# Order and timing of the small parameter loads and DRAM filler stores in the planned preparation of the second layer's attention weights

A Trainium2 kernel in Tile, reviewed for correctness before it was run.

## The reference

~~~python
import numpy as np
import jax
import jax.numpy as jnp
def _softmax(x, axis=-1):
    return jax.nn.softmax(x, axis=axis)
def _gelu(x):
    return jax.nn.gelu(x, approximate=True)
def _silu(x):
    return jax.nn.silu(x)
def _sigmoid(x):
    return jax.nn.sigmoid(x)
def _layernorm(x, axis=-1, eps=1e-05):
    m = jnp.mean(x, axis=axis, keepdims=True)
    v = jnp.var(x, axis=axis, keepdims=True)
    return (x - m) / jnp.sqrt(v + eps)
def _scatter_add(tgt, idx, src, axis=0):
    return tgt.at[idx].add(src)
def _segment_sum(src, seg, n):
    return jax.ops.segment_sum(src, seg, n)
kernel_name = 'mk_seq_postln_d2_jaxref_r4_2f2ebc'
def setup_inputs(seed: int=0):
    np.random.seed(seed)
    _w = jnp.asarray
    def _L0_attn_setup():
        import jax, jax.numpy as jnp
        import numpy as np
        B, T, C, NH = (8, 256, 256, 16)
        HD = C // NH
        EPS = 1e-05
        def _decay_mask(nh, t, dtype):
            gamma = 1.0 - 2.0 ** (-5.0 - jnp.arange(nh, dtype=jnp.float32))
            idx = jnp.arange(t)
            diff = idx[:, None] - idx[None, :]
            mask = diff >= 0
            pow_ = gamma[:, None, None] ** jnp.where(mask, diff, 0).astype(jnp.float32)
            return (jnp.where(mask[None], pow_, 0.0).astype(dtype), gamma.astype(dtype))
        def _reference_tuple_inner(x, past_kv, W_qkv, gn_weight, gn_bias):
            b, t, c = x.shape
            nh = gn_weight.shape[0]
            hd = c // nh
            qkv = x @ W_qkv
            q, k, v = jnp.split(qkv, 3, axis=2)
            split_heads = lambda u: u.reshape(b, t, nh, hd).transpose(0, 2, 1, 3)
            q, k, v = (split_heads(q), split_heads(k), split_heads(v))
            decay, gamma = _decay_mask(nh, t, x.dtype)
            ret = jnp.einsum('bhtd,bhsd->bhts', q, k) * decay
            inner = jnp.einsum('bhts,bhsd->bhtd', ret, v)
            inner_decay = float(nh * hd)
            cross = jnp.einsum('bhtd,hde->bhte', q, past_kv) * inner_decay
            r = inner + cross
            current_kv = gamma[:, None, None] * past_kv + jnp.einsum('bhtd,bhte->bhde', k, v)
            current_kv = current_kv.mean(axis=0)
            y = r.transpose(0, 1, 3, 2)
            mu = y.mean(axis=(1, 2, 3), keepdims=True)
            var = y.var(axis=(1, 2, 3), keepdims=True)
            yn = (y - mu) * jax.lax.rsqrt(var + EPS)
            yn = yn * gn_weight[None, :, None, None] + gn_bias[None, :, None, None]
            out = yn.transpose(0, 3, 1, 2).reshape(b, t, c)
            return (out, current_kv)
        key = jax.random.key(seed)
        k1, k2, k3 = jax.random.split(key, 3)
        x = jax.random.normal(k1, (B, T, C), dtype=jnp.float32)
        past_kv = jax.random.normal(k2, (NH, HD, HD), dtype=jnp.float32) * 0.1
        W_qkv = jax.random.normal(k3, (C, 3 * C), dtype=jnp.float32) * 0.02
        gn_weight = jnp.ones((NH,), dtype=jnp.float32)
        gn_bias = jnp.zeros((NH,), dtype=jnp.float32)
        return {'x': x, 'past_kv': past_kv, 'W_qkv': W_qkv, 'gn_weight': gn_weight, 'gn_bias': gn_bias}
    _L0_attn_in = _L0_attn_setup()
    def _L0_ffn_setup():
        import jax, jax.numpy as jnp
        import numpy as np
        EPS = 1e-06
        LN_EPS = 1e-05
        def _absmean_core(W):
            gamma = jnp.mean(jnp.abs(W)) + EPS
            Ws = W / gamma
            Wq = jnp.sign(Ws) * jnp.minimum(jnp.round(jnp.abs(Ws)), 1.0)
            return (Wq, gamma)
        @jax.custom_vjp
        def absmean(W):
            return _absmean_core(W)[0]
        def _absmean_fwd(W):
            Wq, gamma = _absmean_core(W)
            return (Wq, gamma)
        def _absmean_bwd(gamma, g):
            return (g / gamma,)
        absmean.defvjp(_absmean_fwd, _absmean_bwd)
        def layernorm(x, w, b, eps=LN_EPS):
            mu = jnp.mean(x, axis=-1, keepdims=True)
            var = jnp.mean((x - mu) ** 2, axis=-1, keepdims=True)
            return (x - mu) * jax.lax.rsqrt(var + eps) * w + b
        key = jax.random.key(seed)
        k1, k2, k3 = jax.random.split(key, 3)
        d, h = (256, 1024)
        B, T = (8, 512)
        return {'x': jax.random.normal(k1, (B, T, d), jnp.float32), 'W_fc': jax.random.normal(k2, (h, d), jnp.float32), 'ln_w': jnp.ones((h,), jnp.float32), 'ln_b': jnp.zeros((h,), jnp.float32), 'W_proj': jax.random.normal(k3, (d, h), jnp.float32)}
    _L0_ffn_in = _L0_ffn_setup()
    def _L1_attn_setup():
        import jax, jax.numpy as jnp
        import numpy as np
        EPS = float(np.finfo(np.float32).eps)
        B, S, F_, E, H = (8, 1024, 256, 256, 16)
        HD = E // H
        LAYER = 1
        LAMBDA_INIT = 0.8 - 0.6 * float(np.exp(-0.3 * (LAYER - 1)))
        SCALE = 1.0 / float(np.sqrt(E // 2))
        def _rms(x, g):
            return x * jax.lax.rsqrt(jnp.mean(x * x, axis=-1, keepdims=True) + EPS) * g
        key = jax.random.key(seed)
        ks = jax.random.split(key, 7)
        x = jax.random.normal(ks[0], (B, S, F_), jnp.float32)
        s = 0.02
        Wq = jax.random.normal(ks[1], (E, F_), jnp.float32) * s
        Wk = jax.random.normal(ks[2], (E, F_), jnp.float32) * s
        Wv = jax.random.normal(ks[3], (E, F_), jnp.float32) * s
        W1 = jax.random.normal(ks[4], (E, E), jnp.float32) * s
        W2 = jax.random.normal(ks[5], (E, E), jnp.float32) * s
        lambda_params = jnp.full((4,), 0.8, jnp.float32)
        g1 = jnp.ones((F_,), jnp.float32)
        g2 = jnp.ones((HD,), jnp.float32)
        g3 = jnp.ones((E,), jnp.float32)
        return dict(x=x, Wq=Wq, Wk=Wk, Wv=Wv, lambda_params=lambda_params, g1=g1, g2=g2, g3=g3, W1=W1, W2=W2)
    _L1_attn_in = _L1_attn_setup()
    def _L1_ffn_setup():
        import jax, jax.numpy as jnp
        import numpy as np
        NUM_GROUPS = 2
        EXPERT_CAPACITY = 160
        NUM_SELECTED = 2
        key = jax.random.key(seed)
        k1, k2, k3, k4 = jax.random.split(key, 4)
        B, S, H, E, F = (4, 512, 256, 8, 1024)
        return {'input_emb': jax.random.normal(k1, (B, S, H), dtype=jnp.float32), 'w_router': jax.random.normal(k2, (H, E), dtype=jnp.float32) * 0.02, 'wi': jax.random.normal(k3, (E, H, F), dtype=jnp.float32) * 0.02, 'wo': jax.random.normal(k4, (E, F, H), dtype=jnp.float32) * 0.02}
    _L1_ffn_in = _L1_ffn_setup()
    _d = {'L0_attn_x': _L0_attn_in['x'], 'L0_attn_past_kv': _L0_attn_in['past_kv'], 'L0_attn_W_qkv': _L0_attn_in['W_qkv'], 'L0_attn_gn_weight': _L0_attn_in['gn_weight'], 'L0_attn_gn_bias': _L0_attn_in['gn_bias'], 'L0_ffn_W_fc': _L0_ffn_in['W_fc'], 'L0_ffn_ln_w': _L0_ffn_in['ln_w'], 'L0_ffn_ln_b': _L0_ffn_in['ln_b'], 'L0_ffn_W_proj': _L0_ffn_in['W_proj'], 'L1_attn_Wq': _L1_attn_in['Wq'], 'L1_attn_Wk': _L1_attn_in['Wk'], 'L1_attn_Wv': _L1_attn_in['Wv'], 'L1_attn_lambda_params': _L1_attn_in['lambda_params'], 'L1_attn_g1': _L1_attn_in['g1'], 'L1_attn_g2': _L1_attn_in['g2'], 'L1_attn_g3': _L1_attn_in['g3'], 'L1_attn_W1': _L1_attn_in['W1'], 'L1_attn_W2': _L1_attn_in['W2'], 'L1_ffn_w_router': _L1_ffn_in['w_router'], 'L1_ffn_wi': _L1_ffn_in['wi'], 'L1_ffn_wo': _L1_ffn_in['wo']}
    _x0 = _d['L0_attn_x']
    _d['L0_attn_x'] = jax.random.normal(jax.random.fold_in(jax.random.key(seed), 1), (8, 512, 256), dtype=_x0.dtype)
    del _x0
    return _d
def reference(L0_attn_x, L0_attn_past_kv, L0_attn_W_qkv, L0_attn_gn_weight, L0_attn_gn_bias, L0_ffn_W_fc, L0_ffn_ln_w, L0_ffn_ln_b, L0_ffn_W_proj, L1_attn_Wq, L1_attn_Wk, L1_attn_Wv, L1_attn_lambda_params, L1_attn_g1, L1_attn_g2, L1_attn_g3, L1_attn_W1, L1_attn_W2, L1_ffn_w_router, L1_ffn_wi, L1_ffn_wo):
    def _L0_attn_ref(x, past_kv, W_qkv, gn_weight, gn_bias):
        import jax, jax.numpy as jnp
        import numpy as np
        B, T, C, NH = (8, 256, 256, 16)
        HD = C // NH
        EPS = 1e-05
        def _decay_mask(nh, t, dtype):
            gamma = 1.0 - 2.0 ** (-5.0 - jnp.arange(nh, dtype=jnp.float32))
            idx = jnp.arange(t)
            diff = idx[:, None] - idx[None, :]
            mask = diff >= 0
            pow_ = gamma[:, None, None] ** jnp.where(mask, diff, 0).astype(jnp.float32)
            return (jnp.where(mask[None], pow_, 0.0).astype(dtype), gamma.astype(dtype))
        def _reference_tuple_inner(x, past_kv, W_qkv, gn_weight, gn_bias):
            b, t, c = x.shape
            nh = gn_weight.shape[0]
            hd = c // nh
            qkv = x @ W_qkv
            q, k, v = jnp.split(qkv, 3, axis=2)
            split_heads = lambda u: u.reshape(b, t, nh, hd).transpose(0, 2, 1, 3)
            q, k, v = (split_heads(q), split_heads(k), split_heads(v))
            decay, gamma = _decay_mask(nh, t, x.dtype)
            ret = jnp.einsum('bhtd,bhsd->bhts', q, k) * decay
            inner = jnp.einsum('bhts,bhsd->bhtd', ret, v)
            inner_decay = float(nh * hd)
            cross = jnp.einsum('bhtd,hde->bhte', q, past_kv) * inner_decay
            r = inner + cross
            current_kv = gamma[:, None, None] * past_kv + jnp.einsum('bhtd,bhte->bhde', k, v)
            current_kv = current_kv.mean(axis=0)
            y = r.transpose(0, 1, 3, 2)
            mu = y.mean(axis=(1, 2, 3), keepdims=True)
            var = y.var(axis=(1, 2, 3), keepdims=True)
            yn = (y - mu) * jax.lax.rsqrt(var + EPS)
            yn = yn * gn_weight[None, :, None, None] + gn_bias[None, :, None, None]
            out = yn.transpose(0, 3, 1, 2).reshape(b, t, c)
            return (out, current_kv)
        return _reference_tuple_inner(x, past_kv, W_qkv, gn_weight, gn_bias)[0]
    def _L0_ffn_ref(x, W_fc, ln_w, ln_b, W_proj):
        import jax, jax.numpy as jnp
        import numpy as np
        EPS = 1e-06
        LN_EPS = 1e-05
        def _absmean_core(W):
            gamma = jnp.mean(jnp.abs(W)) + EPS
            Ws = W / gamma
            Wq = jnp.sign(Ws) * jnp.minimum(jnp.round(jnp.abs(Ws)), 1.0)
            return (Wq, gamma)
        @jax.custom_vjp
        def absmean(W):
            return _absmean_core(W)[0]
        def _absmean_fwd(W):
            Wq, gamma = _absmean_core(W)
            return (Wq, gamma)
        def _absmean_bwd(gamma, g):
            return (g / gamma,)
        absmean.defvjp(_absmean_fwd, _absmean_bwd)
        def layernorm(x, w, b, eps=LN_EPS):
            mu = jnp.mean(x, axis=-1, keepdims=True)
            var = jnp.mean((x - mu) ** 2, axis=-1, keepdims=True)
            return (x - mu) * jax.lax.rsqrt(var + eps) * w + b
        h = jnp.einsum('btd,hd->bth', x, absmean(W_fc))
        h = jax.nn.gelu(h, approximate=False)
        h = layernorm(h, ln_w, ln_b)
        return jnp.einsum('bth,dh->btd', h, absmean(W_proj))
    def _L1_attn_ref(x, Wq, Wk, Wv, lambda_params, g1, g2, g3, W1, W2):
        import jax, jax.numpy as jnp
        import numpy as np
        EPS = float(np.finfo(np.float32).eps)
        B, S, F_, E, H = (8, 1024, 256, 256, 16)
        HD = E // H
        LAYER = 1
        LAMBDA_INIT = 0.8 - 0.6 * float(np.exp(-0.3 * (LAYER - 1)))
        SCALE = 1.0 / float(np.sqrt(E // 2))
        def _rms(x, g):
            return x * jax.lax.rsqrt(jnp.mean(x * x, axis=-1, keepdims=True) + EPS) * g
        b, s_len, _ = x.shape
        xn = _rms(x, g1)
        Q = jnp.einsum('bsf,ef->bse', xn, Wq).reshape(b, s_len, H, HD)
        K = jnp.einsum('bsf,ef->bse', xn, Wk).reshape(b, s_len, H, HD)
        V = jnp.einsum('bsf,ef->bse', xn, Wv).reshape(b, s_len, H, HD)
        pQ = jax.nn.elu(Q)
        pK = jax.nn.elu(K)
        Q1, Q2 = jnp.split(pQ, 2, axis=-1)
        K1, K2 = jnp.split(pK, 2, axis=-1)
        kv1 = jnp.einsum('bshe,bshd->bsed', K1, V) * SCALE
        kv2 = jnp.einsum('bshe,bshd->bsed', K2, V) * SCALE
        w1 = jnp.einsum('bshe,bsed->bshd', Q1, kv1)
        w2 = jnp.einsum('bshe,bsed->bshd', Q2, kv2)
        lmb = jnp.exp(lambda_params[0] * lambda_params[1]) - jnp.exp(lambda_params[2] * lambda_params[3]) + LAMBDA_INIT
        attn = w1 - lmb * w2
        attn = (1.0 - LAMBDA_INIT) * _rms(attn, g2)
        attn = attn.reshape(b, s_len, E)
        attn = _rms(attn, g3) + attn
        h = jax.nn.gelu(jnp.einsum('bse,fe->bsf', attn, W1), approximate=False)
        out = jnp.einsum('bsf,ef->bse', h, W2) + attn
        return out
    def _L1_ffn_ref(input_emb, w_router, wi, wo):
        import jax, jax.numpy as jnp
        import numpy as np
        NUM_GROUPS = 2
        EXPERT_CAPACITY = 160
        NUM_SELECTED = 2
        B, S, H = input_emb.shape
        E = w_router.shape[1]
        G = NUM_GROUPS
        T = B * S // G
        C = EXPERT_CAPACITY
        K = NUM_SELECTED
        x = input_emb.reshape(G, T, H)
        router_logits = jnp.einsum('gth,he->gte', x.astype(jnp.float32), w_router.astype(jnp.float32))
        router_probs = jax.nn.softmax(router_logits, axis=-1)
        gate, idx = jax.lax.top_k(router_probs, K)
        mask = jax.nn.one_hot(idx, E, dtype=jnp.float32)
        mask_kt = jnp.swapaxes(mask, 1, 2).reshape(G, K * T, E)
        pos = jnp.cumsum(mask_kt, axis=1) * mask_kt - 1.0
        pos = jnp.swapaxes(pos.reshape(G, K, T, E), 1, 2)
        disp_k = jax.nn.one_hot(pos, C, dtype=jnp.float32) * mask[..., None]
        dispatch = disp_k.sum(axis=2)
        combine = jnp.einsum('gtk,gtkec->gtec', gate, disp_k)
        expert_in = jnp.einsum('gtec,gth->egch', dispatch, x)
        h = jax.nn.relu(jnp.einsum('egch,ehf->egcf', expert_in, wi))
        expert_out = jnp.einsum('egcf,efh->egch', h, wo)
        y = jnp.einsum('gtec,egch->gth', combine, expert_out)
        return y.reshape(B, S, H)
    x = L0_attn_x
    x = _layernorm(x + _L0_attn_ref(x, L0_attn_past_kv, L0_attn_W_qkv, L0_attn_gn_weight, L0_attn_gn_bias), axis=-1)
    x = _layernorm(x + _L0_ffn_ref(x, L0_ffn_W_fc, L0_ffn_ln_w, L0_ffn_ln_b, L0_ffn_W_proj), axis=-1)
    x = _layernorm(x + _L1_attn_ref(x, L1_attn_Wq, L1_attn_Wk, L1_attn_Wv, L1_attn_lambda_params, L1_attn_g1, L1_attn_g2, L1_attn_g3, L1_attn_W1, L1_attn_W2), axis=-1)
    x = _layernorm(x + _L1_ffn_ref(x, L1_ffn_w_router, L1_ffn_wi, L1_ffn_wo), axis=-1)
    return x
_drawn_inputs = setup_inputs
def setup_inputs(seed=0):
    import zlib
    import numpy as np
    out = dict(_drawn_inputs(seed))
    spreads = {'L0_attn_gn_weight': (1.0, 0.2),
     'L0_attn_gn_bias': (0.0, 0.1),
     'L0_ffn_ln_w': (1.0, 0.2),
     'L0_ffn_ln_b': (0.0, 0.1),
     'L1_attn_lambda_params': (0.800000011920929, 0.2),
     'L1_attn_g1': (1.0, 0.2),
     'L1_attn_g2': (1.0, 0.2),
     'L1_attn_g3': (1.0, 0.2)}
    factors = {'L1_ffn_w_router': 2.679, 'L1_ffn_wi': 3.062}
    for name, (base, spread) in spreads.items():
        noise = np.random.default_rng([zlib.crc32(name.encode()), seed]).standard_normal(out[name].shape)
        drawn = base * np.exp(spread * noise) if base else spread * noise
        out[name] = jnp.asarray(drawn.astype(out[name].dtype))
    for name, factor in factors.items():
        out[name] = (out[name] * factor).astype(out[name].dtype)
    return out
~~~

## The kernel before

This version read memory that it had not written, or went out of bounds:

~~~text
RuntimeError: Attempt to read data for sbuf tensor g2_535 (id: 79) accessed memory that's uninitialized
~~~

Parts that the change does not touch are left out, as marked.

~~~python
import bisect
import heapq
from contextlib import ExitStack
import numpy as np
import concourse.bass as bass
import concourse.tile as tile
from concourse import mybir
from concourse._compat import with_exitstack
F32 = mybir.dt.float32
F32R = mybir.dt.float32r
I32 = mybir.dt.int32
AF = mybir.ActivationFunctionType
ALU = mybir.AluOpType
AX = mybir.AxisListType
PSUM = bass.MemoryType.PSUM
DRAM = bass.MemoryType.DRAM
P = 128
B, S, D = 8, 512, 256
NC = S // P
NK = D // P
H, HD = 16, 16
FF = 1024
NF = FF // P
E = 8
G = 2
NT = B * S // P
CAP = 160
TT = NT // G
TG = TT * P
NE2 = E // 2
NSLOT = NE2 * 3 * P
NJ = NSLOT // P
COLS = [P, P, 2 * CAP - 2 * P]
LN_EPS = 1e-5
RMS_EPS = float(np.finfo(np.float32).eps)
LAMBDA_INIT = 0.8 - 0.6 * float(np.exp(-0.3 * 0))
QK_SCALE = 1.0 / float(np.sqrt(D // 2))
PAST_SCALE = float(H * HD)
KEY_MIN = -87.33654
def _constants():
# ... lines 41 to 46 left out
    tabs = {
# ... lines 48 to 58 left out
        "iotam": np.tile(np.arange(E) - E, (P, 1)),
        "base": np.tile((begin + P - 1) / P, (P, 1)),
        "limit": np.tile(begin + P - 1 + CAP, (P, 1)),
        "foursel": (i[:, None] % 32 == np.arange(2 * NJ)[None, :]),
        "iota": np.tile(i, (P, 1)),
# ... lines 64 to 73 left out
def tile_layers(ctx: ExitStack, tc: tile.TileContext, ins, out, at):
    nc = tc.nc
    x_d = ins["L0_attn_x"]
    cpool = ctx.enter_context(tc.tile_pool(name="const", bufs=1))
    dram = ctx.enter_context(tc.tile_pool(name="dram", bufs=1, space=DRAM))
    psum = ctx.enter_context(tc.tile_pool(name="psum", bufs=2, space=PSUM))
# ... lines 80 to 82 left out
    first = cpool.tile([P, P], F32, name="cst_ident")
    nc.sync.dma_start(out=first, in_=ins["constants"][:, at["ident"][0] : at["ident"][1]])
    n_const = max(b for _, b in at.values())
    cst = cpool.tile([P, n_const - P], F32, name="cst")
# ... lines 87 to 99 left out
    mhalf = cpool.tile([P, 1], F32, name="mhalf")
    nc.vector.memset(mhalf, -0.5)
    x3_d = [dram.tile([TG + P, D], F32, name=f"x3_d{g}") for g in range(G)]
    y_d = [dram.tile([TG + P, D], F32, name=f"y_d{g}") for g in range(G)]
    q_d = [dram.tile([2 * D, S], F32, name=f"q_d{i}") for i in range(2)]
    k_d = [dram.tile([2 * D, S], F32, name=f"k_d{i}") for i in range(2)]
    v_d = [dram.tile([P, S * D // P], F32, name=f"v_d{i}") for i in range(2)]
# ... lines 107 to 109 left out
    ACT, DVE, POOL, SP, GELU, EXP, DVS, POOLD = range(8)
    TABLE = 1.3
    OVERLAP = {ACT: 0.1, DVE: 0.08, POOL: 0.03, SP: 0.0}
    HOP, HOP_PE = 0.05, 0.2
    PE_OUT = 0.141
    HELD = 1e9
    LAND = 1.9
    V, A, GP, T = nc.vector, nc.scalar, nc.gpsimd, nc.tensor
    M4, AQ = 4, 10
    NVZ, XH = 2, 2
    HH = 2
    SCM = 8
    XB, TB, EX, B8 = 4, 3, 5, 2
    EW = 3
# ... lines 124 to 154 left out
    def slot_tile(pool, tag, shape, name, dtype=F32):
        t, i = claimed(tag)
        new = pool.tile(shape, dtype, tag=f"{tag}_{i}", bufs=1, name=name)
        Plan.slot_of[id(new)] = new, tag, i, t
        return new
    def give(held, t):
        _, tag, i, _ = Plan.slot_of.pop(id(held))
        Plan.free[tag].append((t, i))
    def op(engine, cost, t, fn, *args, use=None, drop=None, bank=None, **kw):
        if engine in (GELU, EXP):
            cost += 0.0 if engine == Plan.loaded else TABLE
            engine, Plan.loaded = ACT, engine
        users = [engine]
# ... lines 168 to 171 left out
        if use is not None:
            t = max(t, Plan.slot_of[id(use)][3] + HOP)
        length = max(cost - OVERLAP[engine], 0.05)
        found = False
        while not found:
# ... lines 177 to 188 left out
        heapq.heappush(Plan.events, (t, Plan.count, lambda: fn(*args, **kw)))
        t += cost
        if drop is not None:
            give(drop, t)
# ... lines 193 to 195 left out
    def flush(t):
        Plan.flushed = max(t, Plan.flushed)
        while Plan.events and Plan.events[0][0] < t:
            heapq.heappop(Plan.events)[2]()
    def pe(cost):
        start = max(Plan.now, Plan.t)
        if start - Plan.now > 1.5:
            Plan.slow = start + (1.5 if start - Plan.now < 3.0 else 8.0)
        cost += min(max(Plan.slow - start, 0.0) / 2, cost)
        Plan.now = Plan.t = start + cost
        return Plan.now + PE_OUT
    def bank(name):
        i = Plan.banks.index(min(Plan.banks))
        assert Plan.banks[i] < HELD, name
        ps = psum.tile([P, 512], F32, tag=f"bank{i}", bufs=1, name=name)
# ... lines 211 to 298 left out
    def rsqrt_wide(pool, dst, src, scale, eps):
        shape = list(dst.shape)
        v = pool.tile(shape, F32, tag="nw_v", name="nw_v")
        t = pool.tile(shape, F32, tag="nw_t", name="nw_t")
# ... lines 303 to 306 left out
        for _ in range(3):
            nc.vector.tensor_tensor(t, dst, dst, ALU.mult)
            nc.vector.scalar_tensor_tensor(t, t, -0.5, v, ALU.mult, ALU.mult)
            nc.vector.scalar_tensor_tensor(dst, t, 1.5, dst, ALU.add, ALU.mult)
    def transposed(dst, src, t, view=lambda ps: ps, cost=0.44, copy=0.59):
        done = 0.0
        for k in range(NK):
            yield from need(t)
            ps = bank("tp")
            for c in range(NC):
                T.transpose(ps[:, c * P : (c + 1) * P], src[:, c, k * P : (k + 1) * P], ident)
            e = op(ACT, copy, pe(cost), A.copy, dst[:, k], view(ps), bank=ps)
            done = max(done, e)
        return done
    def layernorm(pool, dst, src, ts, on_act=False, keep=False):
# ... lines 322 to 328 left out
        for c in range(NC):
            t = op(DVE, 0.61, ts[c], stats, c, use=ln)
        ready = t = rsqrt(rs, mv[:, :, 1], 1.0, LN_EPS, t)
        if on_act:
            t = op(
# ... lines 334 to 348 left out
        if keep:
            return mv, rs, ready, ends, ln
        give(ln, e)
        return ends
    srcs, gates, logits = {}, {}, {}
    NJK = 2 * TT
    chosen = {}
    def choose(b, pool):
        g, t0 = divmod(b * NC, TT)
        if t0 == 0:
            table = pool.tile([P, E * (1 + NJK) + NJK], F32, tag="chosen", bufs=G, name=f"chosen_{g}")
            M = table[:, : E * (1 + NJK)].rearrange("p (e j) -> p e j", e=E)
# ... lines 361 to 375 left out
        def choice(k):
            j0 = 1 + k * TT + t0
            Mk = M[:, :, j0 : j0 + NC].rearrange("p e t -> p t e")
            nc.vector.tensor_reduce(one, tmp, AX.X, ALU.min)
# ... lines 380 to 389 left out
        def gate_of(k):
            j0 = 1 + k * TT + t0
            Mk = M[:, :, j0 : j0 + NC].rearrange("p e t -> p t e")
            nc.vector.tensor_tensor(tmp, Mk, ex, ALU.mult)
# ... lines 394 to 404 left out
    def route(g, pool):
# ... lines 406 to 408 left out
        N = E * NJK
# ... lines 410 to 486 left out
        gates[g] = cpool.tile([P, NJ], F32, name=f"sgate_{g}")
        srcs[g] = cpool.tile([P, NJ], I32, name=f"srci_{g}")
# ... lines 489 to 503 left out
    with ExitStack() as stages:
        ET = mybir.EngineType
# ... lines 506 to 508 left out
        wts = stages.enter_context(tc.tile_pool(name="wts", bufs=1))
        wk = stages.enter_context(tc.tile_pool(name="wk", bufs=1))
        ffn_stack, ret_stack = ExitStack(), ExitStack()
        fb = ffn_stack.enter_context(tc.tile_pool(name="fb", bufs=1, side="right"))
        ab = ret_stack.enter_context(tc.tile_pool(name="ab", bufs=1))
        wqkv = ab.tile([P, NK, 3 * D], F32, name="wqkv")
        xhs = {}
        HT = S // 2
        def dma(t, out, in_, cost=0.4):
            return op(SP, cost, t, nc.sync.dma_start, out=out, in_=in_) + LAND
        def rows_x(b):
            return x_d[b].rearrange("(c p) d -> p c d", p=P)
        def fetch_half(i):
            b, half = divmod(i, 2)
            xhs[i] = slot_tile(ab, "xh", [P, NC // 2, D], f"xh_{i}")
            return dma(Plan.t, xhs[i], rows_x(b)[:, 2 * half : 2 * half + 2], cost=1.2)
        fetch_half(0)
        dma(0.0, wqkv, ins["L0_attn_W_qkv"].rearrange("(k p) n -> p k n", p=P))
        dma(0.0, cst, ins["constants"][:, P:n_const])
        past = ab.tile([P, 2, HD], F32, name="past")
        dma(0.0, past, ins["L0_attn_past_kv"].rearrange("(m h) d e -> (h d) m e", m=2))
        gn = ab.tile([P, 2, H], F32, name="gn")
        states = [ab.tile([P, 2, 2, 64], F32, name=f"state_{i}") for i in range(2)]
        gnp = ab.tile([P, 2, 2], F32, name="gnp")
        gnt = ab.tile([P, 2, H], F32, name="gnt")
        vzs = [ab.tile([P, 2, H // 2, 48], F32, name=f"vz_{i}") for i in range(NVZ)]
# ... lines 535 to 555 left out
        fcT = fb.tile([P, NK, FF], F32R, name="fcT")
        prT = fb.tile([P, NF, D + 2], F32R, name="prT")
        prbias = fb.tile([P, D], F32, name="prbias")
        prsum = fb.tile([P, D], F32, name="prsum")
        lnf = fb.tile([P, 3, NF], F32, name="lnf")
        lnwb = fb.tile([P, 2, NF], F32, name="lnwb")
        def threshold(name, parts, ts):
            tot = fb.tile([P, len(parts)], F32, name=f"{name}_t")
# ... lines 564 to 574 left out
            half = fb.tile([P, 2], F32, name=f"{name}_h")
# ... lines 576 to 591 left out
        def prepare_ffn():
            big = fb.tile([P, 2, FF * D // P], F32, tag="big", bufs=1, name="prepare")
            w_fc, q_fc = (big[:, i].rearrange("p (n c) -> p n c", n=NF) for i in range(2))
            w_pr, q_pr = (
                slot_tile(wk, "b8", [P, NK, FF], f"pr_{i}") for i in "wq"
            )
            fc_rows = ins["L0_ffn_W_fc"].rearrange("(n p) c -> p n c", p=P)
            pr_rows = ins["L0_ffn_W_proj"].rearrange("(m p) c -> p m c", p=P)
            fours = range(4)
            for i in fours:
                dma(0.0, w_fc[:, 2 * i : 2 * i + 2], fc_rows[:, 2 * i : 2 * i + 2])
            def half_row(x, i):
                return x[:, i // 2, i % 2 * 512 : (i % 2 + 1) * 512]
            for i in fours:
                dma(0.0, half_row(w_pr, i), half_row(pr_rows, i))
            def vectors():
                for j, k in enumerate(("L0_ffn_ln_w", "L0_ffn_ln_b")):
                    with nc.allow_non_contiguous_dma(reason="a vector of 1024, once"):
                        nc.sync.dma_start(
                            out=lnwb[:, j, :], in_=ins[k].rearrange("(n p) -> p n", p=P)
                        )
            op(SP, 0.0, 0.0, vectors)
            def factors():
                w, (two, rest, inv) = lnwb[:, 0, :], (lnf[:, i, :] for i in range(3))
                nc.vector.tensor_scalar(
                    two.bitcast(I32), w.bitcast(I32), 0x7F800000, None, ALU.bitwise_and
                )
                nc.vector.tensor_scalar(two, two, 2.0**126, None, ALU.min)
                nc.vector.tensor_scalar(
                    inv.bitcast(I32), two.bitcast(I32), -1.0, float(254 << 23), ALU.mult, ALU.add
                )
                nc.vector.tensor_tensor(rest, w, inv, ALU.mult)
                nc.vector.tensor_scalar(inv, two, 0.0, None, ALU.is_equal)
                nc.vector.tensor_tensor(rest, rest, inv, ALU.add)
                nc.vector.reciprocal(inv, rest)
                nc.vector.tensor_scalar(inv, inv, -1.0 / FF, None, ALU.mult)
                nc.vector.tensor_copy(prT[:, :, D], inv)
                nc.vector.tensor_tensor(prT[:, :, D + 1], inv, prT[:, :, D].bitcast(F32), ALU.subtract)
            op(DVS, 1.8, 26.0, factors)
            for j, k in enumerate(("L0_attn_gn_weight", "L0_attn_gn_bias")):
                dma(0.0, gn[:, j, :], ins[k].partition_broadcast(P))
            parts = [[big[:, k, i * 512 : (i + 1) * 512] for i in fours] for k in range(2)]
            half, t = yield from threshold("fc", parts[0], [12.5, 13.5, 14.7, 16.2])
            ready = ternary(parts[1], parts[0], half, t)
            parts = [[half_row(w, i) for i in fours] for w in (w_pr, q_pr)]
            half, t = yield from threshold("pr", parts[0], [18.5, 19.5, 20.5, 21.5])
            ready_pr = max(ternary(parts[1], parts[0], half, t))
            for n4 in range(NF // 4):
                for k in range(NK):
                    yield from need(ready[2 * n4 + 1])
                    ps = bank("fc_tp")
                    for n in range(4):
                        T.transpose(
                            ps[:, n * P : (n + 1) * P],
                            q_fc[:, n4 * 4 + n, k * P : (k + 1) * P], ident,
                        )
                    fc_done = op(
                        ACT, 0.6, pe(0.46), A.copy, fcT[:, k, n4 * 512 : (n4 + 1) * 512], ps, bank=ps
                    )
            raw = big[:, 0].rearrange("p (f d) -> p f d", f=NF)
            for n2 in range(NF // 2):
                yield from need(ready_pr)
                ps = bank("pr_tp")
                for n in range(2):
                    for m in range(NK):
                        T.transpose(
                            ps[:, (n * 2 + m) * P : (n * 2 + m + 1) * P],
                            q_pr[:, m, (n2 * 2 + n) * P : (n2 * 2 + n + 1) * P], ident,
                        )
                t = op(
                    ACT, 0.6, pe(0.46), A.copy,
                    raw[:, n2 * 2 : n2 * 2 + 2, :].rearrange("p n d -> p (n d)"), ps, bank=ps,
                )
            give(w_pr, Plan.now)
            give(q_pr, Plan.now)
            for f in range(0, NF, 2):
                w = op(
                    DVS, 0.62, t, V.tensor_tensor, prT[:, f : f + 2, :D], raw[:, f : f + 2],
                    bc(lnf[:, 0, f : f + 2], 2, D), ALU.mult,
                )
            yield from need(t)
            for j, (to, name) in enumerate(((prsum, "pr_sum"), (prbias, "pr_bias"))):
                acc = bank(name)
                for f in range(NF):
                    T.matmul(
                        acc[:, :D], lnwb[:, j, f : f + 1].to_broadcast([P, P]), raw[:, f, :],
                        start=(f == 0), stop=(f == NF - 1),
                    )
                e = op(ACT, 0.4, pe(3.5), A.copy, to, acc[:, :D], bank=acc)
                yield from need(0.0)
            t = max(w, e)
            yield later(t)
            return t
        l1w = ("L1_attn_Wq", "L1_attn_Wk", "L1_attn_Wv", "L1_attn_W1", "L1_attn_W2")
        l1T = wts.tile([P, NK, len(l1w), D], F32, name="l1T")
        g1 = wts.tile([P, NK], F32, name="g1")
        g2b = wts.tile([P, D], F32, name="g2b")
        g3b = wts.tile([P, D], F32, name="g3b")
        lamv = wts.tile([P, 1], F32, name="lamv")
        router = wts.tile([P, NK, 32], F32, name="router")
        lamq = wts.tile([P, 1], F32, name="lamq")
        vts = [wts.tile([P, 16 * NC * HD + HD], F32, name=f"vt_{i}") for i in range(2)]
        def prepare_l1():
            for i in range(2):
                op(POOL, 0.1, Plan.t, GP.memset, vts[i][:, 16 * NC * HD :], 0.0)
            zrow = slot_tile(wk, "ex", [P, D], "zrow")
            t = op(DVE, 0.2, Plan.t, V.memset, zrow, 0.0, use=zrow)
            for g in range(G):
                dma(t, x3_d[g][TG : TG + P, :], zrow)
                dma(t, y_d[g][TG : TG + P, :], zrow)
            give(zrow, t + 4.0)
            t0 = Plan.t
            filler = ins["constants"].rearrange("p n -> (p n)")[: S * D]
            for to, n in ((q_d[0], 32), (k_d[0], 64), (q_d[1], 32), (k_d[1], 64)):
                to = to.rearrange("y n -> (y n)").rearrange("(x w n) -> w x n", x=n, w=2)
                dma(t0, to[1], filler.rearrange("(x n) -> x n", x=n), cost=3.0)
            def vector():
                with nc.allow_non_contiguous_dma(reason="a vector of 256, once"):
                    nc.sync.dma_start(out=g1, in_=ins["L1_attn_g1"].rearrange("(n p) -> p n", p=P))
            op(SP, 0.0, t0, vector)
            dma(t0, g3b, ins["L1_attn_g3"].partition_broadcast(P))
            g2 = wts.tile([P, HD], F32, name="g2")
            dma(t0, g2, ins["L1_attn_g2"].partition_broadcast(P))
            lp = wts.tile([P, 4], F32, name="lp")
            dma(t0, lp, ins["L1_attn_lambda_params"].partition_broadcast(P))
            le = wts.tile([P, 2], F32, name="le")
            lv = lp.rearrange("p (a b) -> p a b", b=2)
            t = op(POOL, 0.3, t0, GP.memset, router, 0.0)
            dma(
                t, router[:, :, :E], ins["L1_ffn_w_router"].rearrange("(k p) e -> p k e", p=P)
            )
            ready = t0 + 9.0
            op(
                DVE, 0.4, ready, V.tensor_scalar, g2b.rearrange("p (h d) -> p h d", d=HD),
                bc(g2, 1, H), 1.0 - LAMBDA_INIT, None, ALU.mult,
            )
            t = op(DVE, 0.2, ready, V.tensor_tensor, le, lv[:, :, 0], lv[:, :, 1], ALU.mult)
            t = op(EXP, 0.2, t, A.activation, le, le, AF.Exp)
            def lam():
                nc.vector.tensor_tensor(lamv, le[:, 1:2], le[:, 0:1], ALU.subtract)
                nc.vector.tensor_scalar(lamv, lamv, LAMBDA_INIT, None, ALU.subtract)
                nc.vector.scalar_tensor_tensor(
                    lamq, second[:, 0:1], lamv, second[:, 1:2], ALU.mult, ALU.add
                )
            op(DVE, 0.4, t, lam)
            for i, k in enumerate(l1w):
                if i:
                    yield from hold("m4")
                w = slot_tile(wk, "m4", [P, NK, D], f"l1w_{i}")
                dma(Plan.t, w, ins[k].rearrange("(m p) c -> p m c", p=P))
                yield from need(max(Plan.t + 6.0, ready))
                ps = bank("l1_tp")
                for kk in range(NK):
                    for m in range(NK):
                        T.transpose(
                            ps[:, (kk * NK + m) * P : (kk * NK + m + 1) * P],
                            w[:, m, kk * P : (kk + 1) * P], ident,
                        )
                t = pe(0.46)
                give(w, t)
                for kk in range(NK):
                    to, got = l1T[:, kk, i, :], ps[:, kk * D : (kk + 1) * D]
                    if i < 2:
                        to = to.rearrange("p (m d h) -> p m h d", m=2, d=HD)
                        got = got.rearrange("p (m h d) -> p m h d", m=2, d=HD)
                    last = ps if kk == NK - 1 else None
                    if i < 3:
                        e = op(
                            ACT, 0.45, t, A.activation, to, got, AF.Copy, scale=g1[:, kk : kk + 1],
                            bank=last,
                        )
                    else:
                        e = op(ACT, 0.4, t, A.copy, to, got, bank=last)
            yield later(e)
            return e
        rTs, x1s, zs, x2s, aps = {}, {}, {}, {}, {}
        def load_x(i):
            t = Plan.t + (4.0 if i == 0 else 22.0 if i < 4 else 5.0)
            if i > 0:
                t = max(t, fetch_half(i))
            yield later(t)
            return t
        def chunks(ap):
            return ap.rearrange("p (c t) -> p c t", t=P)
        def masked(name, ps, mask, t):
            got, done = [], t
            for i in range(4):
                sm = slot_tile(wk, "scm", [P, 4, P], f"{name}_{i}")
                src = ps[i].rearrange("p (h t) -> p h t", h=4)
                if i == 0:
                    e = op(ACT, 0.59, t, A.copy, sm, src, use=sm, bank=ps[i])
                    e = op(POOL, 1.3, e, GP.tensor_tensor, sm, sm, bc(mask, 1, 4), ALU.mult)
                else:
                    e = op(
                        DVE, 0.68, t, V.tensor_tensor, sm, src, bc(mask, 1, 4), ALU.mult, use=sm,
                        bank=ps[i],
                    )
                got.append(sm)
                done = max(done, e)
            return got, done
        halves = {}
        def stage_a0(i):
            xh = xhs.pop(i)
            yield from need(0.0)
            ps = bank("tp")
            for k in range(NK):
                for c in range(2):
                    T.transpose(
                        ps[:, k * HT + c * P : k * HT + (c + 1) * P], xh[:, c, k * P : (k + 1) * P],
                        ident,
                    )
            xT = slot_tile(wk, "T", [P, NK, HT], f"xT_{i}")
            turned = op(
                ACT, 0.59, pe(0.5), A.copy, xT, ps.rearrange("p (k t) -> p k t", k=NK), bank=ps
            )
            give(xh, Plan.now)
            q, qd, kT, qb = (
                slot_tile(ab, "aq", [P, 2, HT], f"{n}_{i}") for n in ("q", "qd", "kT", "qb")
            )
            at_vz = claimed("vz")[1]
            vz = vzs[at_vz]
            Plan.slot_of[i, "vz"] = vz, "vz", at_vz, 0.0
            def spread_table(table):
                return bc(table, 2, 2)
            def split_chunks(ap):
                return ap.rearrange("p m (c t) -> p m c t", t=P)
            for which in range(2):
                yield from need(turned)
                ps = bank("qk_ps")
                for m in range(2):
                    for k in range(NK):
                        T.matmul(
                            ps[:, m * HT : (m + 1) * HT],
                            wqkv[:, k, which * D + m * P : which * D + (m + 1) * P],
                            xT[:, k, :], start=(k == 0), stop=(k == NK - 1),
                        )
                pv = ps.rearrange("p (m t) -> p m t", m=2)
                t = pe(1.73)
                if which == 0:
                    e = op(ACT, 0.59, t, A.copy, q, pv, bank=ps)
                    qe = op(
                        POOL, 1.28, e, GP.tensor_tensor, split_chunks(qd), split_chunks(q),
                        spread_table(qdec), ALU.mult,
                    )
                    lower, upper = slice(64), slice(64, P)
                    kept = dma(e, qb[upper], q[upper], cost=0.5)
                    qs = max(kept, dma(max(qe, kept - LAND), q[upper], qd[lower], cost=0.5))
                    qs = max(qs, dma(qe, qb[lower], qd[upper], cost=0.5))
                else:
                    ke = op(
# ... lines 842 to 861 left out
        def stage_a1(b):
            kd, qz = {}, {}
            def ready(half):
                while 2 * b + half not in halves:
                    yield later(Plan.t + 0.3)
# ... lines 867 to 876 left out
            st = wk.tile([P, NC, 6], F32, tag="gn_st", bufs=4, name=f"gn_st_{b}")
            state = None
            *_, qe, done, _ = yield from ready(0)
            done = max(done, pad_q(0, qe))
            def scores(c, t):
# ... lines 882 to 900 left out
                if c < NC - 1:
                    kd[c] = ab.tile([P, D], F32, tag="kd", bufs=2, name=f"kd_{b}_{c}")
# ... lines 903 to 908 left out
            for c in range(NC):
                q, qd, kT, vz, qb, qs, *_, ve = yield from ready(c // 2)
                if c not in qz:
                    done = max(done, halves[2 * b + 1][7], pad_q(c, halves[2 * b + 1][6]))
# ... lines 913 to 968 left out
                if c < NC - 1:
# ... lines 970 to 978 left out
                    else:
                        fresh = ab.tile([P, 2, 64], F32, tag="fresh", bufs=2, name=f"fresh_{b}_{c}")
# ... lines 981 to 1003 left out
        def stage_a2(b):
            rT, st, ready = rTs.pop(b)
            yield from hold("x")
            x_sb = slot_tile(wk, "x", [P, NC, D], f"x_{b}")
            landed = dma(Plan.t, x_sb, rows_x(b), cost=2.4) + 0.5
            mv = wk.tile([P, 2], F32, tag="gn_mv", name=f"gn_mv_{b}")
            gs = wk.tile([P, 3], F32, tag="gn_s", name=f"gn_s_{b}")
            t = op(DVE, 0.26, ready, V.bn_aggr, mv, st)
            yield from need(t)
            ps = bank("gn_ps")
# ... lines 1014 to 1028 left out
            ga = wk.tile([P, 2, 2], F32, tag="gn_a", name=f"gn_a_{b}")
# ... lines 1030 to 1070 left out
        def stage_b(b):
            x1 = x1s.pop(b)
            st = wk.tile([P, 3, NC], F32, tag="f_st", bufs=2, name=f"f_st_{b}")
            ends = []
            for half in range(2):
# ... lines 1076 to 1095 left out
                hs = fb.tile([P, 2, NF, HT], F32R, tag="big", bufs=1, name=f"fT_{b}_{half}")
                sq = fb.tile([P, HT], F32, tag="fsq", bufs=1, name=f"fsq_{b}_{half}")
# ... lines 1098 to 1190 left out
        def stage_bn(b):
# ... lines 1192 to 1194 left out
            rs1 = wk.tile([P, NC], F32, tag="rms1", bufs=2, name=f"rms1_{b}")
# ... lines 1196 to 1205 left out
        def stage_c1(b):
# ... lines 1207 to 1209 left out
            for c in range(NC):
# ... lines 1211 to 1213 left out
                )
            ready = yield from transposed(
                x2T.rearrange("p k (a t b) -> p k a b t", t=8, b=2), x2n, t,
                lambda ps: ps.rearrange("p (a b t) -> p a b t", b=2, t=8), copy=0.64,
            )
            ends = []
            for which in (1, 0):
                for m in range(NK):
                    yield from need(ready)
                    ps = bank("qk_ps")
                    for k in range(NK):
# ... lines 1225 to 1240 left out
                    if which == 0:
                        to = q_d[b % 2].rearrange("y n -> (y n)").rearrange(
                            "(m x p u) -> m p x u", m=2, x=16, u=32
                        )
                        t = dma(t, to[m, :P], qk.rearrange("p (x u) -> p x u", u=32), cost=2.0)
                    else:
                        to = k_d[b % 2].rearrange("y n -> (y n)").rearrange(
                            "(a m x p u) -> a m p x u", a=2, m=2, x=16, u=16
                        )
                        got = qk.rearrange("p (x a u) -> a p x u", a=2, u=16)
                        t = max(dma(t, to[a, m, :P], got[a], cost=2.0) for a in range(2))
                    give(qk, t)
                    ends.append(t)
            v = x2n.rearrange("p c d -> p (c d)").rearrange("p (h g d) -> p g h d", h=H, g=4)
            for half in range(2):
                yield from need(ready)
                ps = bank("v_ps")
                for g in range(2):
# ... lines 1259 to 1268 left out
            v = x2n.rearrange("p c d -> p (c d)").rearrange("p (h n) -> p h n", h=H)
            to = v_d[b % 2].rearrange("(h t) (q n) -> t q h n", t=8, q=16)
            e = max(dma(t, to[i], v[i::8], cost=0.62) for i in range(8))
            ends.append(e)
            give(x2n, e)
# ... lines 1274 to 1277 left out
        def stage_hd(b):
# ... lines 1279 to 1281 left out
            Plan.slot_of[b, "vt"] = vt, "vt", at_vt, 0.0
            kT = k_d[b % 2].rearrange("y n -> (y n)").rearrange("(w c y n) -> c y w n", w=4, y=P, n=P)
            qT = q_d[b % 2].rearrange("y n -> (y n)").rearrange("(m c y n) -> c y m n", m=2, y=P, n=D)
            for c in range(NC):
                if c > 0:
                    yield from hold_later("hh")
                hh = slot_tile(wk, "hh", [P, 4 * D], f"hh_{b}_{c}")
                t = dma(Plan.t, hh[:, : 2 * D].rearrange("p (w n) -> p w n", w=4), kT[c], cost=0.9)
                t = max(
                    t, dma(Plan.t, hh[:, 2 * D :].rearrange("p (m n) -> p m n", m=2), qT[c], cost=0.8)
                )
                heads[b].append((hh, t))
                if c == 0:
                    vts_of[b] = vt, dma(t - LAND, vt[:, : 16 * NC * HD], v_d[b % 2], cost=1.5)
            yield later(Plan.t)
            return Plan.t
# ... lines 1298 to 1356 left out
        def stage_c2(b):
            x2 = x2s.pop(b)[0]
            ap, t0 = aps.pop(b)
            ah = ap.rearrange("p c h z -> p (c h) z")[:, :, :HD]
            t = slot_tile(wk, "m4", [P, NC, D], f"t_{b}")
            tv = t.rearrange("p c (h d) -> p (c h) d", d=HD)
            hs = wk.tile([P, NC * H], F32, tag="hs", name=f"hs_{b}")
            ss = wk.tile([P, NC * H], F32, tag="hss", name=f"hss_{b}")
            e = op(ACT, 1.06, t0, A.activation, tv, ah, AF.Square)
            e = op(DVE, 1.22, e, V.tensor_reduce, ss, tv, AX.X, ALU.add)
            e = op(DVS, 2.85, e, rsqrt_wide, wk, hs, ss, 1.0 / HD, RMS_EPS)
# ... lines 1368 to 1373 left out
            rs = wk.tile([P, NC], F32, tag="rms3_ss", name="rms3_ss")
# ... lines 1375 to 1381 left out
            for c in range(NC):
                e = op(
                    ACT, 0.5, e, A.activation, t[:, c, :], g3b, AF.Identity,
                    scale=rs[:, c : c + 1], bias=1.0,
                )
# ... lines 1387 to 1420 left out
            e = max(layernorm(wk, xo, a, ts, on_act=True))
            kept = dma(e, rows_of(x3_d, b), xo, cost=2.4)
            kept = max(kept, dma(e, rows_of(y_d, b), xo, cost=2.4))
            yield later(e)
            yield from hold("T")
# ... lines 1426 to 1444 left out
            logits[b] = wk.tile([P, NC, E], F32, tag="logits", bufs=B, name=f"logits_{b}")
# ... lines 1446 to 1454 left out
        def open_experts(k):
            (ret_stack, ffn_stack)[k].close()
            pools[k] = stages.enter_context(
                tc.tile_pool(name=f"mo{k}", bufs=1, side=("left", "right")[k], reuse_waits="tile")
# ... lines 1459 to 1464 left out
        def load_expert(i):
# ... lines 1466 to 1470 left out
            elif i in spare_w:
                wi = slot_tile(wk, "b8", [P, NK, FF], f"wi_{i}")
                wo = slot_tile(wk, "b8", [P, NF, D], f"wo_{i}")
                landed = dma(t, wi, ins["L1_ffn_wi"][e].rearrange("(k p) f -> p k f", p=P), cost=5.0)
                weights[i] = wi, wo, None
                t = max(
                    landed,
                    dma(t, wo, ins["L1_ffn_wo"][e].rearrange("(f p) d -> p f d", p=P), cost=5.0),
                )
            else:
                k = claimed("w")[1]
                pool = pools[0 if k < 2 else 1]
                wi = pool.tile([P, NK, FF], F32, tag=f"wi{k}", bufs=1, name=f"wi_{i}")
                landed = dma(t, wi, ins["L1_ffn_wi"][e].rearrange("(k p) f -> p k f", p=P), cost=5.0)
                wo = pool.tile([P, NF, D], F32, tag=f"wo{k}", bufs=1, name=f"wo_{i}")
                weights[i] = wi, wo, k
                t = max(
                    landed,
                    dma(t, wo, ins["L1_ffn_wo"][e].rearrange("(f p) d -> p f d", p=P), cost=5.0),
                )
            yield later(t)
# ... lines 1492 to 1625 left out
        def meet():
            g = G - 1
            token = pools[0].tile([P, 3], F32, tag="tail_token", name="tail_token")
            row = pools[0].tile([P, 3], I32, tag="tail_row", name="tail_row")
# ... lines 1630 to 1679 left out
        def finish_last():
            y, (_, row) = tail["y"], tail["same"]
            written = []
            between = pools[0].tile([P, 1], F32, tag="tail_gap", name="tail_gap")
            rows = out.rearrange("b s d -> (b s) d")
            st = pools[0].tile([P, 3, 6], F32, tag="tail_st", name="tail_st")
            mv = pools[0].tile([P, 3, 2], F32, tag="tail_mv", name="tail_mv")
            rs = pools[0].tile([P, 3], F32, tag="tail_rs", name="tail_rs")
# ... lines 1688 to 1694 left out
            def put(j, n):
# ... lines 1696 to 1700 left out
                for store in stored:
                    tc.add_manual_dep(
                        w.ins, store.ins.name,
                        mybir.DependencyInfo(
                            mybir.DependencyClass.Sync, mybir.DependencyReason.DATA
# ... lines 1706 to 1708 left out
                for other in written:
                    tc.declare_no_dep(w.ins, other.ins, reason="the same bytes")
                written.append(w)
            ready = []
            for j, n in enumerate(COLS):
                ps = tail["ps"][j]
                t = op(
                    DVE, 0.42, Plan.t, V.tensor_tensor, zs[j], zs[j], ps[:n, :D], ALU.add, bank=ps
                )
                ready.append(op(DVS, 0.75, t, stats, j, n))
            e = max(ready[:2])
            e = op(
                POOL, 0.68, e, GP.tensor_tensor, rs[:, :2], rs[:, :2], mhalf.to_broadcast([P, 2]),
                ALU.pow,
            )
            n = COLS[2]
            e2 = op(POOL, 0.56, ready[2], GP.tensor_tensor, rs[:n, 2:], rs[:n, 2:], mhalf[:n], ALU.pow)
            for j, n in enumerate(COLS):
                t = op(
# ... lines 1728 to 1733 left out
        def finish(b):
            g = b * G // B
            z = slot_tile(wk, "x", [P, NC, D], f"z_{b}")
            t = Plan.t
            landing = dma(t, z, rows_of(y_d, b), cost=2.4)
            landing = max(landing, t + (9.0 if g == 0 else 4.0 + 2.9 * (b - B // G)))
            yield later(landing)
# ... lines 1741 to 1855 left out
_INS = [
    "L0_attn_x", "L0_attn_past_kv", "L0_attn_W_qkv", "L0_attn_gn_weight", "L0_attn_gn_bias",
    "L0_ffn_W_fc", "L0_ffn_ln_w", "L0_ffn_ln_b", "L0_ffn_W_proj",
    "L1_attn_Wq", "L1_attn_Wk", "L1_attn_Wv", "L1_attn_lambda_params",
    "L1_attn_g1", "L1_attn_g2", "L1_attn_g3", "L1_attn_W1", "L1_attn_W2",
    "L1_ffn_w_router", "L1_ffn_wi", "L1_ffn_wo",
]
def kernel(**inputs):
    import concourse.bacc as bacc
    from concourse.bass_utils import run_bass_kernel_spmd
    nc = bacc.Bacc("TRN2", target_bir_lowering=False, num_devices=1)
    constants, at = _constants()
    arrays, ins = {}, {}
    for name, a in [(n, inputs[n]) for n in _INS] + [("constants", constants)]:
        a = np.ascontiguousarray(a)
        arrays[f"in_{name}"] = a
        ins[name] = nc.dram_tensor(
            f"in_{name}", a.shape, mybir.dt.from_np(a.dtype), kind="ExternalInput"
        ).ap()
    out = nc.dram_tensor("out_0", (B, S, D), F32, kind="ExternalOutput").ap()
    with tile.TileContext(nc) as tc:
        tile_layers(tc, ins, out, at)
    r = run_bass_kernel_spmd(nc, [arrays], core_ids=[0])
    return r.results[0]["out_0"]
~~~

## The change

`prepare_l1` sets up the L1 attention weights, the broadcast parameter vectors and the padding of the DRAM scratch tensors `q_d` and `k_d`. The change issues the short parameter loads (`g3b`, `g2`, `lp`) first on the sync queue and derives `ready` from their planned landing times. The four long filler stores follow at `ready`, so they no longer delay the vectors that the VectorE operations read. The filler still gives the unwritten halves of `q_d` and `k_d` defined contents before `stage_hd` loads whole rows.

~~~diff
--- before.py
+++ after.py
@@ -700,28 +700,28 @@
                 dma(t, x3_d[g][TG : TG + P, :], zrow)
                 dma(t, y_d[g][TG : TG + P, :], zrow)
             give(zrow, t + 4.0)
             t0 = Plan.t
-            filler = ins["constants"].rearrange("p n -> (p n)")[: S * D]
-            for to, n in ((q_d[0], 32), (k_d[0], 64), (q_d[1], 32), (k_d[1], 64)):
-                to = to.rearrange("y n -> (y n)").rearrange("(x w n) -> w x n", x=n, w=2)
-                dma(t0, to[1], filler.rearrange("(x n) -> x n", x=n), cost=3.0)
             def vector():
                 with nc.allow_non_contiguous_dma(reason="a vector of 256, once"):
                     nc.sync.dma_start(out=g1, in_=ins["L1_attn_g1"].rearrange("(n p) -> p n", p=P))
             op(SP, 0.0, t0, vector)
-            dma(t0, g3b, ins["L1_attn_g3"].partition_broadcast(P))
+            ready = dma(t0, g3b, ins["L1_attn_g3"].partition_broadcast(P))
             g2 = wts.tile([P, HD], F32, name="g2")
-            dma(t0, g2, ins["L1_attn_g2"].partition_broadcast(P))
+            ready = max(ready, dma(t0, g2, ins["L1_attn_g2"].partition_broadcast(P)))
             lp = wts.tile([P, 4], F32, name="lp")
-            dma(t0, lp, ins["L1_attn_lambda_params"].partition_broadcast(P))
+            ready = max(ready, dma(t0, lp, ins["L1_attn_lambda_params"].partition_broadcast(P)))
             le = wts.tile([P, 2], F32, name="le")
             lv = lp.rearrange("p (a b) -> p a b", b=2)
             t = op(POOL, 0.3, t0, GP.memset, router, 0.0)
             dma(
                 t, router[:, :, :E], ins["L1_ffn_w_router"].rearrange("(k p) e -> p k e", p=P)
             )
-            ready = t0 + 9.0
+            ready = max(ready, t0 + 9.0)
+            filler = ins["constants"].rearrange("p n -> (p n)")[: S * D]
+            for to, n in ((q_d[0], 32), (k_d[0], 64), (q_d[1], 32), (k_d[1], 64)):
+                to = to.rearrange("y n -> (y n)").rearrange("(x w n) -> w x n", x=n, w=2)
+                dma(ready, to[1], filler.rearrange("(x n) -> x n", x=n), cost=3.0)
             op(
                 DVE, 0.4, ready, V.tensor_scalar, g2b.rearrange("p (h d) -> p h d", d=HD),
                 bc(g2, 1, H), 1.0 - LAMBDA_INIT, None, ALU.mult,
             )
~~~

## The check

The check is the build for the chip, then a run in the instruction-level simulator with its race detector on. The run must end, and the outputs must be finite and agree with the reference within bounds. The ways it can end:

A. it passes
B. a data race: two accesses to the same memory (SBUF, PSUM or DRAM) that nothing orders, a PSUM bank conflict among them
C. a semaphore race: a wait that different increments can meet, or an increment or clear that is not ordered with a wait and can change what the wait sees
D. deadlock or hang: instructions wait on each other for ever, whether the build finds the cycle, the simulator stops, or the run times out
E. NaN or inf turns up in an output or on the way
F. wrong values: finite, but they differ from the reference by more than the check allows
G. a read of memory that was never written or still holds another tile's data, or an access out of bounds
H. the build refuses the kernel: no space, an operand or instruction that the hardware rules do not allow, or a check of the builder such as low-precision accumulation
I. the chip stops the program with an error

## The review, before the run

The kernel is emitted in planned time. `op` reserves an engine interval and pushes the instruction on `Plan.events`, and `flush` emits events in time order. TensorE calls such as `T.transpose` are made directly when the generator resumes. Tile derives dependencies from emission order, so a consumer emitted ahead of its DMA reads unwritten bytes. Every planned time must therefore cover the real position in the SP queue.

**The old fault.** Four fillers of `cost=3.0` reserved about 12 µs of SP before `g2`, while its reader was planned at `t0 + 9.0`. Now `ready` is the maximum of `t0 + 9.0` and the returned times for `g3b`, `g2` and `lp`, each including `LAND`. The reads of `g2` and `lp` start at `ready`, after both loads are emitted. This is closed.

**g1.** `op(SP, 0.0, t0, vector)` needs only a 0.05 slot and is requested before `g3b`, so it goes out no later than `g3b`. Its readers follow `need(max(..., ready))`. Safe.

**router.** The load waits for the time of the Pool memset, and its use is far later. Safe.

**Filler geometry.**
- For `q_d`, `x=32, w=2, n=4096` matches the half left by `to[m, :P]` in a `(m x p u)` view with 256 `p`.
- For `k_d`, `x=64, n=2048` matches likewise.
- The source length 131072 equals 32·4096 and 64·2048.

Disjoint halves are written, and the readers in `stage_hd` come after `stage_c1`, which needs `l1T`. The order is safe. Whether the finite filler is numerically inert depends on omitted code.

**Other SP users.** `load_x`, `stage_a0`, `stage_a2`, `stage_hd`, `load_expert` and `finish` all take the returned time of `dma`. A longer SP queue only delays them.

**The weight loop deserves the least trust.**

`dma(Plan.t, w, ins[k].rearrange(...))`
`yield from need(max(Plan.t + 6.0, ready))`

The return value of `dma` is discarded. The wait assumes that SP issues the load within 6 µs.

- Trip 0: `Plan.t` is still `t0`. SP has room between the short loads (ending around `t0 + 3` to `t0 + 4`) and `ready`, about `t0 + 9`. `l1w_0` fits there and its transposes start at `ready` or later. Safe.
- Trip 1: the generator resumes at `ready` or later, spends 0.46 µs on PE and requests `l1w_1` at about `ready + 0.5`.
  - The fillers were reserved at `ready` and, if SP was empty there, hold it until `ready + 12`, so the load is planned at about `ready + 12`.
  - The wait is `Plan.t + 6.0`, about `ready + 6.5`, and `ready` no longer raises it.
  - The transposes of `w[:, m, ...]` are then emitted about 5 µs before their DMA is flushed.
- Trip 2: it resumes near `ready + 6.5`, its load queues behind `l1w_1` near `ready + 12.4`, and its wait ends near `ready + 13`. The margin is close to nothing if other stages queue on SP.

With `M4 = 4`, `hold("m4")` need not delay trip 1. Two things could hide the fault. Contention for PE could delay the two resumes by more than about 5.5 µs in total. Earlier SP reservations could instead split the fillers and leave a gap of 0.4. The scheduler loop and the gap search are not shown, so neither can be counted on.

If the transposes go first, they read a slot that `l1w_1` has not written. The simulator refuses that, as it did for `g2`.

**Races, semaphores, PSUM.** Tile generates the synchronisation and the change touches no bank. The filler stores and `stage_c1` stores are on DRAM tiles that Tile tracks.

**Build.** Tiles, shapes and pool sizes are unchanged, and the previous version built.

Chances: A 31%, B 3%, C 1%, D 3%, E 2%, F 6%, G 51%, H 2%, I 1%.
Forecast: G

## The result

The version produced NaN or inf.

~~~text
NonfiniteError: l1_tp_728 has 32768 nan elements, 100%
~~~

## The repair

A later version passed the same check. Against the failing version:

~~~diff
--- before.py
+++ after.py
@@ -732,20 +732,20 @@
                 nc.vector.tensor_scalar(lamv, lamv, LAMBDA_INIT, None, ALU.subtract)
                 nc.vector.scalar_tensor_tensor(
                     lamq, second[:, 0:1], lamv, second[:, 1:2], ALU.mult, ALU.add
                 )
             op(DVE, 0.4, t, lam)
             for i, k in enumerate(l1w):
                 if i:
                     yield from hold("m4")
                 w = slot_tile(wk, "m4", [P, NK, D], f"l1w_{i}")
-                dma(Plan.t, w, ins[k].rearrange("(m p) c -> p m c", p=P))
-                yield from need(max(Plan.t + 6.0, ready))
+                landed = dma(Plan.t, w, ins[k].rearrange("(m p) c -> p m c", p=P), cost=1.3)
+                yield from need(max(landed, Plan.t + 6.0, ready))
                 ps = bank("l1_tp")
                 for kk in range(NK):
                     for m in range(NK):
                         T.transpose(
                             ps[:, (kk * NK + m) * P : (kk * NK + m + 1) * P],
                             w[:, m, kk * P : (kk + 1) * P], ident,
                         )
                 t = pe(0.46)
                 give(w, t)
~~~

## Why

**The fault.** The weight loop of `prepare_l1` discards the time that its load returns:

`dma(Plan.t, w, ins[k].rearrange("(m p) c -> p m c", p=P))`
`yield from need(max(Plan.t + 6.0, ready))`

`dma` goes through `op`, which only pushes the instruction on `Plan.events`; `flush` emits it once planned time has passed its start. `T.transpose` is called directly when the generator resumes. If the wait ends before the planned start of the load, the transposes are emitted first. Tile then has no earlier write of `w` for them to wait on.

**The arithmetic.** It takes the sync queue as otherwise free, and takes no delay from PE or from `hold("m4")`.

- The change reserves four stores of `cost=3.0` from `ready`, so they hold SP until about `ready + 12`.
- Trip 0 (`l1w_0`): no yield comes before it, so `Plan.t` is still `t0` and the load can go in ahead of `ready`.
- Trip 1 (`l1w_1`): the generator resumes at `ready` or later and adds `pe(0.46)`. The load is requested near `ready + 0.5` but can start only near `ready + 12`. The wait ends near `ready + 6.5`, and `ready` no longer raises it. The transposes come out some 5 µs of planned time too early.

**The message.** The simulator fills unwritten memory with NaN. By this account the transposes carried it from `w` into the PSUM tile `l1_tp`; the message names only `l1_tp`. That tile has 128 × 512 = 65536 elements, while the message counts 32768 at 100%. This equals 128 × 256, the slice `ps[:, kk * D : (kk + 1) * D]` that the ScalarE copy reads. The size therefore fits a check of that operand; this is an inference.

**What the change did.** It cured the `g2` read by putting the three vector loads ahead of the fillers, so that `ready` covers them. The loop's wait was already a guess. With the fillers reserved at `t0`, `l1w_0` would have queued behind them too, against a wait of `t0 + 9.0`. That run stopped first at `g2`, so this is not shown.

**The repair.** `landed = dma(...)` together with `need(max(landed, Plan.t + 6.0, ready))` removes the fault. `landed` is the planned end of the load plus `LAND`, so the load's event lies before the resume time and is flushed before any transpose is emitted. Tile then sees write before read and makes the real wait. This cures the order rather than hiding the NaN, and by the code shown it does not depend on what else is reserved on SP.

`cost=1.3` in place of the default 0.4 changes the planned length of the load. By the code it is not needed for the order; the repair without it is not run. Nothing else changed.

**Not settled.**

- Which trip produced `l1_tp_728`: the message does not say, and the gap search in `op` is among the lines left out.
- Why this read surfaced as NaN when the read of `g2` was refused as uninitialized. The `g2` reader is a VectorE `tensor_scalar` and this one a TensorE transpose, but nothing shown says that the engine decides it.

## On a chip

Yes: transposes emitted ahead of their load have no wait on it, so on a chip they would turn whatever the slot held into `l1T`, and the L1 projections would be wrong. This rests on the code and on the Trainium skill's "DMA: Bandwidth & Descriptors", which gives the full count of the DMA's completion semaphore as the sign that its data has landed; no chip run is shown.

## The review in hindsight

The review found the cause before the run. It named the discarded return value of `dma`, worked trip 1 out as a load near `ready + 12` against a wait near `ready + 6.5`, and called the weight loop the place that deserves the least trust. The repair changes exactly those two lines.

The letter was wrong: it forecast G and the result was E, to which it gave 2%. The step that failed is "The simulator refuses that, as it did for `g2`." One refusal, of a VectorE read, was carried over to a TensorE read without asking whether both are treated alike. Two facts were there beforehand: unwritten memory is filled with NaN, and the reader is a direct `T.transpose` into PSUM followed by a ScalarE copy. They make NaN in `l1_tp` a plausible first symptom. They did not decide between the two letters, but they called for a much larger share for E.

The review rightly said that the unshown gap search could hide the fault.

## What to carry to other kernels

Where a planner emits instructions in planned time, check that every reader waits at least until its own load has been emitted; the time returned by the load tracks this, and a fixed allowance such as `Plan.t + 6.0` does not. The planned time orders emission alone; the wait on the data is still the semaphore that Tile then generates. When long transfers are moved on a queue, recheck every later load on that queue whose returned time is dropped: curing one early read can leave or create another. A read emitted ahead of its write may show as NaN one buffer downstream rather than as a refused read, so trace a NaN in a PSUM tile back to the operand's load.
